# A change to a kernel

A Trainium2 kernel in raw Bass. Each change is traced through the code before it is run; then its result is given, and at the end why.

## The inputs

From the reference program:

~~~python
kernel_name = 'mk_gnn_preln_d4_gnn_r8_776d1c'
~~~

The reference program's inputs, by name, type and shape:

~~~text
x: float32 [12500, 128]
src: int32 [200000]
dst: int32 [200000]
edge_attr_128: float32 [200000, 128]
edge_attr_3: float32 [200000, 3]
edge_type_8: int32 [200000]
edge_weight: float32 [200000]
L0_gnn_bases: float32 [4, 128, 128]
L0_gnn_w_comp: float32 [8, 4]
L1_gnn_W_up0: float32 [32, 32]
L1_gnn_W_up1: float32 [32, 32]
L1_gnn_mlp_w0: float32 [8, 64]
L1_gnn_mlp_b0: float32 [64]
L1_gnn_mlp_w1: float32 [64, 64]
L1_gnn_mlp_b1: float32 [64]
L1_gnn_mlp_w2: float32 [64, 128]
L1_gnn_mlp_b2: float32 [128]
L1_gnn_W_out0: float32 [64, 32]
L1_gnn_W_out1: float32 [64, 32]
L2_gnn_Wl: float32 [128, 128]
L2_gnn_bl: float32 [128]
L2_gnn_W0: float32 [128, 128]
L2_gnn_b0: float32 [128]
L2_gnn_W2: float32 [128, 128]
L2_gnn_b2: float32 [128]
L2_gnn_gamma: float32 [128]
L2_gnn_beta: float32 [128]
L3_gnn_W1: float32 [128, 128]
L3_gnn_b1: float32 [128]
L3_gnn_W2: float32 [128, 128]
L3_gnn_b2: float32 [128]
~~~

## The kernel

This version passes the check below. Parts that the changes do not touch are left out, as marked.

~~~python
import concourse.bass as bass
from concourse import mybir
from contextlib import ExitStack
P = 128
NODES = 12500
EDGES = 200000
FEAT = 128
RELS = 8
BASES = 4
MUL = 32
CENTERS = 8
GT = 8
IG = 4
IT = GT * IG
ITS = -(-EDGES // (P * IT))
GROUPS = ITS * IG
TILES = GROUPS * GT
W = 80
UNITS = 25
NB = 4 * UNITS
NP = NB * P
KV = -(-NP // W)
ADDR_MAX = NP - W
EPS = 1e-5
COPIES = 4
# ... lines 26 to 31 stand in the diff
EARLY = dict(bases=BASES * 128, wcomp=RELS * BASES, w0=128, w0t=128, b2a=128, b2b=128, kvec=KV, iota=128, before=128)
def offsets(table):
    at, out = 0, {}
# ... lines 35 to 38 left out
RES_AT, RES_N = offsets(RES)
EARLY_AT, EARLY_N = offsets(EARLY)
EARLY_FROM = 5120
def gnn_kernel(nc, x, src, dst, srcl, dstl, etype, eweight, radii, evec, rbf, resident, early, out):
    fp32 = mybir.dt.float32
    bf16 = mybir.dt.bfloat16
    i32 = mybir.dt.int32
    ALU = mybir.AluOpType
    ACT = mybir.ActivationFunctionType
    AX = mybir.AxisListType
    MAX = bass.bass_isa.ReduceOp.max
    ds = bass.ds
# ... lines 51 to 57 stand in the diff
    drow_d = nc.dram_tensor("drow_d", [GROUPS, GT * P], i16).ap()
    sidx = nc.dram_tensor("sidx", [ITS, P, IT], i32).ap()
    accs = [nc.dram_tensor(f"acc{c}", [NP, FEAT], fp32).ap() for c in range(COPIES)]
    ctx = ExitStack()
    with ctx:
        def sb(name, shape, dt=fp32):
            return ctx.enter_context(nc.sbuf_tensor(name, shape, dt))
        def sem(name):
            return ctx.enter_context(nc.semaphore(name))
        X = sb("X", [P, NB, FEAT])
        A0 = sb("A0", [P, NP])
        A1 = sb("A1", [P, NP])
        WORK = sb("WORK", [P, 9568])
        R = sb("R", [P, RES_N])
# ... lines 72 to 83 left out
        BANK = [ctx.enter_context(nc.psum_tensor(f"BANK{b}", [P, 512], fp32)) for b in range(8)]
        def res(name, rows=P):
            a, b = RES_AT[name]
            return R[0:rows, a:b]
        def work(at, n, rows=P):
            return WORK[0:rows, at:at + n]
# ... lines 90 to 96 left out
        h1 = work(7424, 512)
        h2 = work(7936, 512)
        emb = work(8448, 512)
        scals = work(8960, 256).rearrange("p (s t m) -> p s t m", s=2, t=4)
# ... lines 101 to 106 stand in the diff
        dst_bits = work(4096 + 2 * TILES, TILES).bitcast(bf16).rearrange("p (k n) -> p k n", k=2)
        rbf_t = A0[:, 0:2048].rearrange("p (s n) -> p s n", s=2)
        srow = A0[:, 2048:3072].bitcast(i16).rearrange("p (s n) -> p s n", s=2)
        drow = A0[:, 3072:4096].bitcast(i16).rearrange("p (s n) -> p s n", s=2)
# ... lines 111 to 119 left out
        hrow = work(1024, 512).rearrange("p (s b f) -> p s b f", s=2, b=2)
        hT = work(1536, 512).rearrange("p (s b f) -> p s b f", s=2, b=2)
        trow = work(2048, 512).rearrange("p (s b f) -> p s b f", s=2, b=2)
        stat = work(2560, 6 * NB).rearrange("p (b c) -> p b c", c=6)
        rstd = work(3160, NB)
        nmr = work(3260, NB)
# ... lines 126 to 128 left out
        t0row = work(6656, 2048).rearrange("p (s n) -> p s n", s=2)
        wall = work(3712, RELS * 128)
        gmin = work(8704, GROUPS)
        base = work(8900, GROUPS)
        dmax = work(9096, 2)
        kcmp = work(9100, KV)
# ... lines 135 to 146 stand in the diff
        part_i = A1[:, 5 * TILES:6 * TILES].bitcast(i32)
        earlier = A1[:, 5 * TILES:6 * TILES]
        sidx_f = A1[:, 6 * TILES:7 * TILES]
        sidx_i = A1[:, 7 * TILES:8 * TILES].bitcast(i32)
        beforeb = A1b[:, 25088:25088 + 128]
        dstl_i = A0[0:LIN, 4 * TILES:4 * TILES + 2048].bitcast(i32)
# ... lines 153 to 169 stand in the diff
        GATHER = (0, 1, 3, 4)
        COUNTED = (0, 3)
        rows_in = {p: [sem(f"rows_in{p}{j}") for j in range(IG)] for p in GATHER}
        idx_in = [sem(f"idx_in{h}") for h in range(2)]
        sel_ready = {p: sem(f"sel_ready{p}") for p in GATHER}
        aggs = {p: sem(f"aggs{p}") for p in GATHER}
# ... lines 176 to 181 stand in the diff
        s_wsel, s_t, s_scal, s_u = (sem(n) for n in ("s_wsel", "s_t", "s_scal", "s_u"))
        emb_pad = sem("emb_pad")
        s_dstl, s_srcl, s_rows16, s_rows_out, s_sidx, s_sidx_out = (
            sem(n) for n in ("s_dstl", "s_srcl", "s_rows16", "s_rows_out", "s_sidx", "s_sidx_out"))
# ... lines 186 to 199 left out
        hrow_ok, turned, ht_ok, made, row_ok = (sem(n) for n in ("hrow_ok", "turned", "ht_ok", "made", "row_ok"))
        made0, row0_a, row0_v = sem("made0"), sem("row0_a"), sem("row0_v")
        normed, affine, keep_ok = sem("normed"), sem("affine"), sem("keep_ok")
        fin = sem("fin")
        row_out = [sem(f"row_out{s}") for s in range(2)]
        carried = sem("carried")
        credits = [(staged, 2), (projected, 2), (added, 2), (hrow_ok, 2), (turned, 2), (ht_ok, 2), (made, 2),
# ... lines 207 to 213 stand in the diff
            eng.wait_ge(s_nr, 1)
            return eng.value_load(NRI[0:1, 0:1], min_val=1, max_val=KV + 1)
        def apart(eng):
# ... lines 217 to 222 stand in the diff
        STAGED = (1, 2, 4, 5)
        HROWS = (0, 1, 2)
        ROWS = (1, 2, 3, 4, 5)
        @block.sync
# ... lines 227 to 250 stand in the diff
                    sp.wait_ge(row0_a, 2 * i + s + 3)
                    sp.wait_ge(row0_v, 2 * i + s + 3)
# ... lines 253 to 268 stand in the diff
                    for s in range(2):
                        sp.wait_ge(row_ok, units_before(k, ROWS) + 2 * i + s + 3)
                        sp.dma_start(view[ds(4 * i + 2 * s, 2)].rearrange("b p f -> p b f"), trow[:, s])\
                          .then_inc(row_out[s], 16)
# ... lines 273 to 280 left out
            def index_pass(p):
                with sp.Fori(0, nr) as r:
                    with sp.Fori(0, ITS) as i:
                        n = r * ITS + i
                        for h in range(2):
                            load_indices(p, h, i, n)
                            for k in range(2 if p == 0 else 0):
                                g = 4 * n + 2 * h + k
# ... lines 289 to 300 stand in the diff
                    load_indices(1, 0, i, n)
                    sp.wait_ge(h1_mm, 4 * n + 1)
                    sp.dma_start(emb[0:64, :], emb_d[ds(i, 1)].rearrange("a q n -> (a q) n")).then_inc(emb_in, 16)
# ... lines 304 to 311 left out
            for acc in accs:
                sp.dma_start(acc.rearrange("(p b) f -> p (b f)", p=P), A0[:, :]).then_inc(zero_out, 16)
            store_rows(2, tabs[2])
            sp.wait_ge(zero_out, 16 * COPIES)
            for s in range(2):
                sp.wait_ge(row_out[s], stored(3))
            sp.dma_start(dsts_i, dst).then_inc(s_dsts, 16)
            with sp.Fori(0, nr) as r:
                sp.wait_ge(moved[2], 2 * r + 1)
                apart(sp)
                with sp.Fori(0, ITS) as i:
                    n = r * ITS + i
                    for j in range(IG):
# ... lines 325 to 335 left out
                        sp.dma_start(drow[0:W, k], drow_d[ds(4 * i + j, 1), :].to_broadcast([W, GT * P])).then_inc(rbf_in[k], 16)
# ... lines 337 to 341 left out
            for c in range(COPIES):
                sp.wait_ge(scat[c], 16 * 2 * GROUPS * nr)
                apart(sp)
            with sp.Fori(0, UNITS) as i:
                for s in range(2):
                    sp.wait_ge(projected, units_before(3, SUMS) + 2 * i + s + 1)
# ... lines 348 to 356 left out
            for s in range(2):
                sp.wait_ge(row_out[s], stored(6))
        @block.gpsimd
        def _(pool):
            pool.wait_ge(s_gmin, 1)
            pool.partition_all_reduce(base, gmin, P, MAX).then_inc(s_gall, 1)
# ... lines 363 to 369 stand in the diff
                    for j in range(IG):
                        if j % 2 == 0:
                            pool.wait_ge(idx_in[j // 2], 16 * (2 * ITS * nr + n + 1))
                        for t in range(GT):
# ... lines 374 to 383 left out
                            pool.indirect_dma_start(accs[c], bass.IndirectOffsetOnAxis(IDX[:, j // 2, col:col + 1], 0),
                                                    ring[:, j, t, :], None, compute_op=ALU.add).then_inc(scat[c], 16)
                with pool.Fori(0, nr) as r:
# ... lines 387 to 389 left out
                    for c in range(COPIES):
                        pool.wait_ge(scat[c], 16 * 2 * GROUPS * (r + 1))
            for p in range(5):
                for s in range(2):
                    pool.wait_ge(row_out[s], stored(p + 1))
# ... lines 395 to 417 left out
                if p == 0:
                    pool.wait_ge(acc_done[0], 2 + GROUPS * nr)
                    apart(pool)
                    pool.wait_ge(s_sidx_out, 16)
                    pool.memset(A1[:, :], 0.0).then_inc(s_zero1, 1)
                if p < 4:
                    pool.wait_ge(staged, 2 + units_before(p + 2, STAGED))
                    pool.memset(A0[:, :], 0.0).then_inc(s_zero0[p + 1], 1)
        @block.scalar
        def _(act):
            act.dma_start(R[:, :], resident).then_inc(s_res, 16)
            act.wait_ge(s_res, 16)
            def root(which):
                act.wait_ge(s_var, which + 1)
                nc.scalar.activation(rstd, var, ACT.Sqrt, bias=res("eps")).then_inc(s_sd, 1)
            def degree_roots(k):
                act.wait_ge(s_deg, k + 1)
                nc.scalar.activation(DEG[:, k], DEG[:, k], ACT.Sqrt).then_inc(s_degr, 1)
            def stage_sums(k):
                halves = (A0, A1) if k == 2 else (A0,)
                with act.Fori(0, UNITS) as i:
                    for s in range(2):
                        u = units_before(k, SUMS) + 2 * i + s
                        act.wait_ge(projected, u + 1)
                        for a, half in enumerate(halves):
                            last = nc.scalar.activation(stage[:, s, a, :], half[:, ds(256 * (2 * i + s), 256)], ACT.Copy)
# ... lines 444 to 469 stand in the diff
            root(1)
            def transposed_rows(k, which):
# ... lines 472 to 486 stand in the diff
            with act.Fori(0, nr) as r:
                with act.Fori(0, ITS) as i:
                    for j in range(IG):
                        g = 4 * (r * ITS + i) + j
                        act.wait_ge(h1_mm, g + 2)
                        act.wait_ge(h2_mm, g + 1)
                        nc.scalar.activation(h1, BANK[0][:, :], ACT.Silu, bias=res("mb0")).then_inc(h1_ok, 1)
                        act.wait_ge(h2_mm, g + 2)
                        act.wait_ge(w_mm, 2 * g + 1)
                        nc.scalar.activation(h2, BANK[1][:, :], ACT.Silu, bias=res("mb1")).then_inc(h2_ok, 1)
            act.wait_ge(acc_done[1], 2 + GROUPS * nr)
# ... lines 498 to 500 left out
            def silu2(m, s):
                act.wait_ge(c_mm, m + 5)
                act.wait_ge(m_mm, m + 1)
                nc.scalar.activation(hs2[:, s], BANK[s][:, :], ACT.Silu, bias=res("cb0")).then_inc(c_ok, 1)
            def copy_m(m, s):
                act.wait_ge(m_mm, m + 3)
                act.wait_ge(msg_ok[1], m + 7)
                nc.scalar.activation(mout[:, s], BANK[2 + s][:, :], ACT.Copy).then_inc(m_cp, 1)
# ... lines 509 to 555 left out
        def _(v):
            done = [0]
            def step(ins):
                done[0] += 1
                ins.then_inc(chain, 1)
                v.wait_ge(chain, done[0])
# ... lines 562 to 573 left out
            v.tensor_reduce(dmax[:, 0:1], DREL[:, :], AX.X, ALU.max).then_inc(s_dmax, 1)
# ... lines 575 to 580 left out
            v.tensor_scalar(NRW[:, :], NRW[:, :], float(W), None, ALU.mult).then_inc(s_nr, 1)
            v.wait_ge(s_dstl, 16)
            lin = dstl_i.rearrange("p (g n) -> p g n", g=2)
            step(v.tensor_reduce(low, lin, AX.X, ALU.min))
            v.tensor_tensor(dstl_s.rearrange("p (g n) -> p g n", g=2), lin,
                            low.unsqueeze(2).to_broadcast([LIN, 2, GT * P]), ALU.subtract).then_inc(s_rows16, 1)
            v.wait_ge(s_srcl, 16)
# ... lines 588 to 594 stand in the diff
            bases = early_w("bases").rearrange("p (b f) -> p b f", b=BASES)
            for rel in range(RELS):
                m = wall[:, 128 * rel:128 * rel + 128]
# ... lines 598 to 618 left out
            v.tensor_scalar(res("woa")[32:64, :], res("woa")[32:64, :], 3.0 ** -0.5, None, ALU.mult).then_inc(s_ew, 1)
            v.wait_ge(s_cmm, 1)
            v.tensor_copy(CW[:, :], BANK[7][:, 0:128]).then_inc(s_cok, 1)
            def finish_stats(which):
                v.wait_ge(stats, LASTU * (which + 1))
                step(v.tensor_tensor(mean, stat[:, :, 1], stat[:, :, 4], ALU.add))
                step(v.tensor_tensor(dif, stat[:, :, 1], stat[:, :, 4], ALU.subtract))
                step(v.tensor_tensor(var, stat[:, :, 2], stat[:, :, 5], ALU.add))
                step(v.tensor_tensor(dif, dif, dif, ALU.mult))
                step(v.tensor_scalar(dif, dif, 0.25, None, ALU.mult))
                v.scalar_tensor_tensor(out=var, in0=var, scalar=1.0 / FEAT, in1=dif, op0=ALU.mult, op1=ALU.add)\
                 .then_inc(s_var, 1)
                v.wait_ge(s_sd, which + 1)
                step(v.reciprocal(rstd, rstd))
                v.scalar_tensor_tensor(out=nmr, in0=mean, scalar=-0.5, in1=rstd, op0=ALU.mult, op1=ALU.mult)\
                 .then_inc(s_norm, 1)
            def row_stats(rows_of, b0):
                for b in range(2):
                    at = ds(b0 + b, 1)
                    last = v.bn_stats(stat[:, at, :].rearrange("p b c -> p (b c)"), rows_of(b))
# ... lines 639 to 685 stand in the diff
                if p == 1:
                    v.wait_ge(aggs[p], 2 * g + 2)
                else:
                    v.wait_ge(aggs[p], g + 3)
                at = sel[:, j % 2]
# ... lines 691 to 697 left out
            def accumulate(p, i, j, g):
                start = v.value_load(ADDR[0:1, ds(4 * i + j, 1)], min_val=0, max_val=ADDR_MAX)
                v.wait_ge(aggs[p], 2 * g + 6 if p == 1 else g + 5)
                v.wait_ge(acc_done[p], g + 2)
                if p == 1:
                    part = A1[:, ds(start, W)]
                    v.tensor_tensor(part, part, BANK[6 + j % 2][:, 0:W], ALU.add)
                part = A0[:, ds(start, W)]
                v.tensor_tensor(part, part, BANK[4 + j % 2][:, 0:W], ALU.add).then_inc(acc_done[p], 1)
            def move_windows(p, r):
                v.wait_ge(sel_ready[p], GROUPS * (r + 1))
                v.tensor_scalar(DREL[:, :], DREL[:, :], float(W), None, ALU.subtract).then_inc(moved[p], 1)
                v.tensor_scalar(ADDR[:, :], ADDR[:, :], float(W), float(ADDR_MAX), ALU.add, ALU.min).then_inc(moved[p], 1)
            def reset_windows(p):
                v.wait_ge(moved[p], 2 * nr + 1)
                step(v.tensor_scalar(DREL[:, :], DREL[:, :], NRW[:, 0:1], None, ALU.add))
                step(v.tensor_copy(ADDR[:, :], ADDR0[:, :]))
            def plain_pass(p):
                deg = DEG[:, COUNTED.index(p)] if p in COUNTED else None
                v.wait_ge(s_zero0[p], 1)
                with v.Fori(0, nr) as r:
                    v.wait_ge(moved[p], 2 * r + 1)
                    apart(v)
                    if p in COUNTED:
                        before = COUNTED.index(p) * nr
                        v.wait_ge(deg_ok, GROUPS * (before + r) + 1)
                        apart(v)
                        v.memset(deg, 0.0).then_inc(deg_zero, 1)
                        v.wait_ge(deg_zero, before + r + 1)
                        apart(v)
                    with v.Fori(0, ITS) as i:
# ... lines 729 to 734 stand in the diff
                                v.wait_ge(hist_mm, c + 1)
                                for k, (at, wide) in enumerate(((0, P), (P, NB))):
                                    last = v.tensor_tensor(oh[:, :, at:at + wide],
# ... lines 738 to 751 left out
                            if p in COUNTED:
                                v.wait_ge(hist_mm, c + 2)
                                v.wait_ge(deg_ok, c + 1)
                                v.tensor_tensor(deg, deg, BANK[6][:, 0:NB], ALU.add).then_inc(deg_ok, 1)
# ... lines 756 to 760 left out
            def sums(k, add):
                with v.Fori(0, UNITS) as i:
                    for s in range(2):
                        u = 2 * i + s
                        v.wait_ge(projected, units_before(k, SUMS) + u + 3)
                        add(u, s)
            def add_to(k, rows, scale):
                def add(u, s):
                    both = rows[:, ds(2 * u, 2), :]
                    v.scalar_tensor_tensor(out=both, in0=BANK[s][:, 0:256].rearrange("p (b f) -> p b f", b=2), scalar=scale,
                                           in1=both, op0=ALU.mult, op1=ALU.add).then_inc(added, 1)
                    v.wait_ge(added, units_before(k, SUMS) + u + 3)
# ... lines 773 to 775 left out
            def clip_degrees(k):
                v.wait_ge(deg_ok, (k + 1) * (GROUPS * nr) + 1)
# ... lines 778 to 781 left out
            v.wait_ge(same0_ok, GROUPS * nr + 2)
# ... lines 783 to 785 left out
            v.tensor_tensor(sidx_i, sidx_f, srcs_i, ALU.add).then_inc(s_sidx, 1)
            clip_degrees(0)
            sums(1, add_to(1, X, 1.0))
            invert_roots(0)
# ... lines 790 to 810 stand in the diff
                w4 = BANK[2 + s][:, :].rearrange("p (t k m) -> p t k m", t=4, k=4)
                rows = ring[:, j, 4 * s:4 * s + 4, :]
                sc = rows[:, :, 0:32]
# ... lines 814 to 820 left out
                v.tensor_tensor(m2, vv, y, ALU.mult).then_inc(s_t, 1)
                v.wait_ge(w_mm, m + 2)
                v.tensor_tensor(scal, w4[:, :, 1], sc, ALU.mult).then_inc(s_scal, 1)
                v.wait_ge(s_t, m + 1)
                v.tensor_tensor(ubuf, m2[:, :, 0], m2[:, :, 1], ALU.add).then_inc(s_u, 1)
                v.tensor_tensor(M[:, :, 0:32], w4[:, :, 0], sc, ALU.mult)
                v.wait_ge(s_u, 2 * m + 1)
                v.tensor_tensor(ubuf, ubuf, m2[:, :, 2], ALU.add).then_inc(s_u, 1)
# ... lines 829 to 832 left out
                v.tensor_tensor(m2, vv, w4[:, :, 2].unsqueeze(2).to_broadcast([P, 4, 3, 32]), ALU.mult).then_inc(msg_ok[0], 1)
            for s in range(2):
                v.wait_ge(row_out[s], stored(2))
            v.memset(emb[64:128, :], 0.0).then_inc(emb_pad, 1)
            v.wait_ge(s_zero0[1], 1)
            v.wait_ge(s_zero1, 1)
# ... lines 839 to 845 stand in the diff
                        if j % 2 == 0:
                            v.wait_ge(y_in[j // 2], 16 * (n + 1))
# ... lines 848 to 857 stand in the diff
            finish_stats(2)
            table_rows(2)
            v.wait_ge(s_dsts, 16)
# ... lines 861 to 877 left out
            with v.Fori(0, nr) as r:
                v.wait_ge(moved[2], 2 * r + 1)
# ... lines 880 to 931 left out
            def conv_rows(k, bias):
                def add(u, s):
# ... lines 934 to 949 left out
            for k, bias in ((4, "gb1"), (5, "gb2")):
# ... lines 951 to 955 left out
                with v.Fori(0, UNITS) as i:
                    for s in range(2):
                        u = 2 * i + s
                        v.wait_ge(projected, units_before(k, SUMS) + u + 3)
                        t, rows = rows_of(u, s)
                        v.wait_ge(row_out[s], stored(k) + 16 * i)
                        if k == 4:
                            v.tensor_tensor(rows, t, DEG[:, 0, ds(2 * u, 2)].unsqueeze(2).to_broadcast([P, 2, FEAT]),
                                            ALU.mult).then_inc(row_ok, 1)
                        else:
                            v.tensor_tensor(rows, t, X[:, ds(2 * u, 2), :], ALU.add).then_inc(row_ok, 1)
        @block.tensor
        def _(pe):
            mm = nc.tensor.matmul
            ident = res("ident")
            pe.wait_ge(s_early, 16)
            mm(BANK[7][:, 0:128], early_w("w0"), early_w("w0t"), start=True, stop=True).then_inc(s_cmm, 1)
# ... lines 973 to 994 stand in the diff
                        n = r * ITS + i
                        for j in range(IG):
                            g = 4 * n + j
# ... lines 998 to 1012 left out
            def project(k):
                with pe.Fori(0, UNITS) as i:
                    for s in range(2):
# ... lines 1016 to 1023 left out
                        pe.wait_ge(staged, units_before(k, STAGED) + 2 * i + s + 3)
                        for b in range(2):
# ... lines 1026 to 1029 left out
                            elif k == 2:
                                mm(to, half, res("woa"), start=True, stop=False)
                                last = mm(to, stage[:, s, 1, 128 * b:128 * b + 128], res("wob"), start=False, stop=True)
                            else:
# ... lines 1034 to 1049 stand in the diff
            def first_hidden(n, j):
                g = 4 * n + j
                if j == 0:
                    pe.wait_ge(emb_in, 16 * (n + 1))
                pe.wait_ge(h1_ok, g + 1)
                mm(BANK[0][:, :], res("ew")[:, 128 * j:128 * j + 128], emb, start=True, stop=True).then_inc(h1_mm, 1)
            def second_hidden(g):
                pe.wait_ge(h1_ok, g + 2)
                pe.wait_ge(h2_ok, g + 1)
                mm(BANK[1][:, :], res("w1b"), h1, start=True, stop=True).then_inc(h2_mm, 1)
# ... lines 1060 to 1083 left out
            with pe.Fori(0, nr) as r:
                def turn1(n, is_last):
                    for j in range(IG):
                        g = 4 * n + j
                        more = j + 1 < IG or not is_last
                        if more:
                            second_hidden(g + 1)
                        for s in range(2):
                            sums1(j, g, s)
                            if more:
                                weights1(g + 1, s)
                            if s == 0 and (j + 2 < IG or not is_last):
                                first_hidden(n + (j + 2) // IG, (j + 2) % IG)
# ... lines 1097 to 1165 left out
def _laid_out(inputs):
# ... lines 1167 to 1175 left out
    src = edges(a["src"].astype(np.int32), NODES).reshape(ITS, IT, P).transpose(0, 2, 1)
    dst = edges(a["dst"].astype(np.int32), NODES).T
    srcl = edges(a["src"].astype(np.int32), NODES).reshape(LIN, 2 * GT * P)
    dstl = edges(a["dst"].astype(np.int32), NODES).reshape(LIN, 2 * GT * P)
# ... lines 1180 to 1189 stand in the diff
    def put(name, value, rows=slice(None)):
        lo, hi = RES_AT[name]
        res[rows, lo:hi] = value
# ... lines 1193 to 1231 left out
    def put_early(name, value):
        lo, hi = EARLY_AT[name]
# ... lines 1234 to 1259 left out
~~~

## The check

Each version is built for the chip and then run in the instruction-level simulator with its race detector on. The run must end, and the outputs must be finite and agree with the reference within bounds. A version can fail by a data race, a semaphore race, a deadlock, NaN or inf, wrong values, a read of memory that it has not written, or a refusal by the build. The simulator fills memory that was never written with NaN and refuses most reads of bytes that still belong to an earlier tile.

## Change 1, to the kernel above

~~~diff
--- before.py
+++ after.py
@@ -26,6 +26,7 @@
 SPARE = NP - P
 LIN = GROUPS // 2
 LASTU = 2 * UNITS
+X_PARTS = ((0, 24), (24, 52), (52, 76), (76, NB))
 RES = dict(wup=128, woa=128, wob=128, ew=IG * 128, w1b=128, w2p=256, w2t=128, wlt=128,
            bl=128, gamma=128, beta=128, g1=128, g2=128, gb1=128, gb2=128,
            ident=128, mb0=1, mb1=1, cb0=1, ncen=1, rowm=3, rowno=1, eps=1)
@@ -51,7 +52,7 @@
     tab0 = nc.dram_tensor("tab0", [NP * RELS, FEAT], fp32).ap()
     tabs = [tab0] + [nc.dram_tensor(f"tab{p}", [NP, FEAT], fp32).ap() for p in range(1, 5)]
     idx0 = nc.dram_tensor("idx0", [ITS, P, IT], i32).ap()
-    emb_d = nc.dram_tensor("emb_d", [2 * UNITS, 64, 512], fp32).ap()
+    emb_d = nc.dram_tensor("emb_d", [ITS, 64, 512], fp32).ap()
     y_d = nc.dram_tensor("y_d", [ITS, P, 3 * IT], fp32).ap()
     i16 = mybir.dt.int16
     srow_d = nc.dram_tensor("srow_d", [GROUPS, GT * P], i16).ap()
@@ -101,6 +102,11 @@
         ubufs = work(9216, 256).rearrange("p (s t m) -> p s t m", s=2, t=4)
         ybuf = work(9472, 96).rearrange("p (h t c) -> p h t c", h=2, c=3)
         srow0 = work(7200, 1024).bitcast(i16).rearrange("p (s n) -> p s n", s=2)
+        rbuf = work(6400, 512, 64)
+        ebuf = work(8736, 512, 64)
+        vbuf = work(9248, 3 * IT).rearrange("p (t c) -> p t c", c=3)
+        vsq = work(9248 + 3 * IT, 3 * IT).rearrange("p (t c) -> p t c", c=3)
+        vlen = work(9248 + 6 * IT, IT)
         same0 = work(8224, 512).bitcast(bf16).rearrange("p (t e) -> p t e", t=GT)
         dsts_i = work(4096, TILES).bitcast(i32)
         dpart_i = work(4096 + TILES, TILES).bitcast(i32)
@@ -135,12 +141,8 @@
         b2f = work(9264, 128)
         A1b = A1[:, :].bitcast(bf16)
         dst_i = A0[:, 0:TILES].bitcast(i32)
-        src_i = A0[:, TILES:2 * TILES].bitcast(i32)
         typ_i = A0[:, 2 * TILES:3 * TILES].bitcast(i32)
         idx_i = A0[:, 3 * TILES:4 * TILES].bitcast(i32)
-        vec = A1[:, 0:3 * TILES].rearrange("p (t c) -> p t c", c=3)
-        vsq = A1[:, 3 * TILES:6 * TILES].rearrange("p (t c) -> p t c", c=3)
-        vlen = A1[:, 6 * TILES:7 * TILES]
         ew_t = A1[:, 0:TILES]
         src_bits = A1b[:, 2 * TILES:4 * TILES].rearrange("p (k n) -> p k n", k=2)
         srcs_i = A1[:, 3 * TILES:4 * TILES].bitcast(i32)
@@ -153,17 +155,16 @@
         srcl_i = A0[0:LIN, 4 * TILES + 2048:4 * TILES + 4096].bitcast(i32)
         low = A0[0:LIN, 4 * TILES + 4096:4 * TILES + 4098]
         dstl_s = A0[0:LIN, 11000:11000 + 1024].bitcast(i16)
-        srcl_s = X[0:LIN, 90:98, :].rearrange("p b f -> p (b f)").bitcast(i16)
+        srcl_s = A1[0:LIN, 6 * TILES:6 * TILES + 1024].bitcast(i16)
         s_res = sem("s_res")
         s_early = sem("s_early")
         s_x = [sem(f"s_x{c}") for c in range(4)]
         s_dst, s_src, s_typ = sem("s_dst"), sem("s_src"), sem("s_typ")
-        s_vec, s_rad, s_ewt, s_srcs, s_dsts = (sem(n) for n in ("s_vec", "s_rad", "s_ewt", "s_srcs", "s_dsts"))
-        s_idxc, s_idx0, s_ystored, s_emb = (sem(n) for n in ("s_idxc", "s_idx0", "s_ystored", "s_emb"))
+        s_ewt, s_dsts = sem("s_ewt"), sem("s_dsts")
+        s_idxc, s_idx0 = sem("s_idxc"), sem("s_idx0")
         chain = sem("chain")
         s_gmin, s_gall, s_dmax, s_dall, s_nr = (sem(n) for n in ("s_gmin", "s_gall", "s_dmax", "s_dall", "s_nr"))
-        s_cmm, s_cok, s_wall, s_ysum, s_ysq, s_y = (sem(n) for n in ("s_cmm", "s_cok", "s_wall", "s_ysum", "s_ysq", "s_y"))
-        s_clip, s_sq, s_exp, s_embok, s_ew = (sem(n) for n in ("s_clip", "s_sq", "s_exp", "s_embok", "s_ew"))
+        s_cmm, s_cok, s_ew = sem("s_cmm"), sem("s_cok"), sem("s_ew")
         s_zero0 = [sem(f"s_zero0{p}") for p in range(5)]
         s_zero1 = sem("s_zero1")
         s_deg, s_degr = sem("s_deg"), sem("s_degr")
@@ -176,6 +177,10 @@
         acc_done = {p: sem(f"acc_done{p}") for p in GATHER}
         moved = [sem(f"moved{p}") for p in range(5)]
         oh_ready, hist_mm, deg_ok, deg_zero = (sem(n) for n in ("oh_ready", "hist_mm", "deg_ok", "deg_zero"))
+        vec_in, y_step, len_ok, root_ok, y_ok, y_out = (
+            sem(n) for n in ("vec_in", "y_step", "len_ok", "root_ok", "y_ok", "y_out"))
+        rad_in, clip_ok, square_ok, exp_ok, emb_ok, emb_out = (
+            sem(n) for n in ("rad_in", "clip_ok", "square_ok", "exp_ok", "emb_ok", "emb_out"))
         emb_in = sem("emb_in")
         y_in = [sem(f"y_in{h}") for h in range(2)]
         h1_mm, h1_ok, h2_mm, h2_ok, w_mm = (sem(n) for n in ("h1_mm", "h1_ok", "h2_mm", "h2_ok", "w_mm"))
@@ -207,7 +212,7 @@
                    (row_ok, 2), (made0, 3), (row0_a, 2), (row0_v, 2), (hist_mm, 1), (deg_ok, 1),
                    (h1_mm, 1), (h1_ok, 1), (h2_mm, 1), (h2_ok, 1), (w_mm, 1), (c_mm, 4), (c_ok, 2), (m_mm, 2),
                    (same0_ok, 2), (rows_mm, 4), (same_ok, 3), (m_cp, 2), (comb_mm, 4), (scat_ok, 2), (ring_free, IG - 1)]
-        credits += [(s, 1) for s in moved + row_out]
+        credits += [(s, 1) for s in moved + row_out + [y_out, emb_out, emb_ok]]
         credits += [(s, 4) for s in aggs.values()] + [(s, 2) for s in acc_done.values()] + [(s, 8) for s in msg_ok]
         block = ctx.enter_context(nc.Block())
         def rounds(eng):
@@ -217,6 +222,15 @@
             eng.sem_inc(carried, 1)
         def stored(k):
             return 1 + (16 * (NB // 2 + UNITS * (k - 1)) if k else 0)
+        def one_ahead(eng, first, second):
+            first(0, 0)
+            with eng.Fori(0, UNITS - 1) as i:
+                for s in range(2):
+                    first(2 * i + s + 1, 1 - s)
+                    second(2 * i + s, s)
+            first(LASTU - 1, 1)
+            second(LASTU - 2, 0)
+            second(LASTU - 1, 1)
         def units_before(k, stages):
             return LASTU * sum(1 for j in stages if j < k)
         SUMS = (1, 2, 3, 4, 5)
@@ -227,24 +241,18 @@
         def _(sp):
             sp.dma_start(dst_i, dst).then_inc(s_dst, 16)
             sp.dma_start(work(EARLY_FROM, EARLY_N), early).then_inc(s_early, 16)
-            for c in range(3):
-                sp.dma_start(X[:, 25 * c:25 * c + 25, :], x[25 * c:25 * c + 25].rearrange("b p f -> p b f"))\
-                  .then_inc(s_x[c], 16)
-            sp.dma_start(src_i.rearrange("p (i t) -> p i t", t=IT), src.rearrange("i p t -> p i t")).then_inc(s_src, 16)
-            sp.dma_start(typ_i, etype).then_inc(s_typ, 16)
-            sp.dma_start(A1[:, 0:3 * TILES], evec).then_inc(s_vec, 16)
+            for c, (lo, hi) in enumerate(X_PARTS):
+                sp.dma_start(X[:, lo:hi, :], x[lo:hi].rearrange("b p f -> p b f")).then_inc(s_x[c], 16)
             sp.dma_start(dstl_i, dstl).then_inc(s_dstl, 16)
             sp.dma_start(srcl_i, srcl).then_inc(s_srcl, 16)
+            sp.dma_start(srcs_i.rearrange("p (i t) -> p i t", t=IT), src.rearrange("i p t -> p i t")).then_inc(s_src, 16)
+            sp.dma_start(typ_i, etype).then_inc(s_typ, 16)
+            sp.dma_start(ew_t, eweight).then_inc(s_ewt, 16)
             sp.wait_ge(s_rows16, 2)
             sp.dma_start(drow_d.rearrange("(p g) n -> p (g n)", g=2), dstl_s).then_inc(s_rows_out, 16)
             sp.dma_start(srow_d.rearrange("(p g) n -> p (g n)", g=2), srcl_s).then_inc(s_rows_out, 16)
-            sp.wait_ge(s_rows_out, 32)
-            sp.dma_start(X[:, 75:100, :], x[75:100].rearrange("b p f -> p b f")).then_inc(s_x[3], 16)
             sp.wait_ge(s_idxc, 1)
             sp.dma_start(idx0.rearrange("i p t -> p i t"), idx_i.rearrange("p (i t) -> p i t", t=IT)).then_inc(s_idx0, 16)
-            sp.wait_ge(s_idx0, 16)
-            sp.wait_ge(s_nr, 1)
-            sp.dma_start(A0[:, :], radii).then_inc(s_rad, 16)
             tab0_v = tab0.rearrange("(b p r) f -> b p (r f)", p=P, r=RELS)
             with sp.Fori(0, NB // 2) as i:
                 for s in range(2):
@@ -253,16 +261,6 @@
                     sp.dma_start(tab0_v[ds(2 * i + s, 1)].rearrange("b p f -> (b p) f"), t0row[:, s])\
                       .then_inc(row_out[s], 16)
             nr = rounds(sp)
-            sp.wait_ge(s_y, 1)
-            sp.dma_start(y_d.rearrange("i p t -> p i t"), A1[:, 0:3 * TILES].rearrange("p (i t) -> p i t", t=3 * IT))\
-              .then_inc(s_ystored, 16)
-            sp.wait_ge(s_embok, 1)
-            for h in range(2):
-                sp.dma_start(emb_d[UNITS * h:UNITS * (h + 1)].rearrange("i q n -> q i n"),
-                             A1[64 * h:64 * h + 64, :].rearrange("q (i n) -> q i n", n=512)).then_inc(s_emb, 16)
-            sp.wait_ge(s_emb, 32)
-            sp.dma_start(ew_t, eweight).then_inc(s_ewt, 16)
-            sp.dma_start(srcs_i.rearrange("p (i t) -> p i t", t=IT), src.rearrange("i p t -> p i t")).then_inc(s_srcs, 16)
             def store_rows(k, table):
                 view = table.rearrange("(b p) f -> b p f", p=P)
                 with sp.Fori(0, UNITS) as i:
@@ -289,12 +287,32 @@
                                 sp.wait_ge(same0_ok, g + 1)
                                 sp.dma_start(srow0[:, k], srow_d[ds(4 * i + 2 * h + k, 1), :].to_broadcast([P, GT * P]))\
                                   .then_inc(srow0_in[k], 16)
+                            if p == 0 and h == 0:
+                                sp.wait_ge(y_out, 16 * n + 1)
+                                sp.dma_start(vbuf.rearrange("p t c -> p (t c)"), evec[:, ds(3 * IT * i, 3 * IT)])\
+                                  .then_inc(vec_in, 16)
+                                sp.wait_ge(emb_ok, n + 1)
+                                sp.dma_start(rbuf, radii[ds(i, 1)].rearrange("a q n -> (a q) n")).then_inc(rad_in, 16)
+                        if p == 0:
+                            sp.wait_ge(y_ok, n + 1)
+                            sp.dma_start(y_d[ds(i, 1)].rearrange("a p t -> (a p) t"), vbuf.rearrange("p t c -> p (t c)"))\
+                              .then_inc(y_out, 16)
+                            sp.wait_ge(emb_ok, n + 2)
+                            sp.dma_start(emb_d[ds(i, 1)].rearrange("a q n -> (a q) n"), ebuf).then_inc(emb_out, 16)
+            for s in range(2):
+                sp.wait_ge(row_out[s], stored(1))
+            sp.wait_ge(s_idx0, 16)
+            sp.wait_ge(s_rows_out, 32)
             index_pass(0)
             sp.wait_ge(s_sidx, 1)
             sp.dma_start(sidx.rearrange("i p t -> p i t"), sidx_i.rearrange("p (i t) -> p i t", t=IT)).then_inc(s_sidx_out, 16)
             store_rows(1, tabs[1])
             for s in range(2):
                 sp.wait_ge(row_out[s], stored(2))
+            sp.wait_ge(y_out, 16 * ITS * nr + 1)
+            apart(sp)
+            sp.wait_ge(emb_out, 16 * ITS * nr + 1)
+            apart(sp)
             with sp.Fori(0, nr) as r:
                 with sp.Fori(0, ITS) as i:
                     n = r * ITS + i
@@ -363,7 +381,8 @@
             pool.wait_ge(s_dmax, 1)
             pool.partition_all_reduce(dmax[:, 1:2], dmax[:, 0:1], P, MAX).then_inc(s_dall, 1)
             nr = rounds(pool)
-            pool.wait_ge(s_embok, 1)
+            pool.wait_ge(s_idx0, 16)
+            pool.wait_ge(s_rows_out, 32)
             pool.memset(A0[:, :], 0.0).then_inc(s_zero0[0], 1)
             def scatter_pass():
                 def turn2(n, is_first):
@@ -444,26 +463,30 @@
                         last.then_inc(staged, 1)
             root(0)
             act.wait_ge(s_norm, 1)
-            with act.Fori(0, UNITS) as i:
-                for s in range(2):
-                    u = 2 * i + s
-                    act.wait_ge(turned, u + 1)
-                    for b in range(2):
-                        at = ds(2 * u + b, 1)
-                        last = nc.scalar.activation(hrow[:, s, b, :], X[:, at, :].rearrange("p b f -> p (b f)"), ACT.Relu,
-                                                    bias=nmr[:, at], scale=rstd[:, at])
-                    last.then_inc(hrow_ok, 1)
-                    for b in range(2):
-                        act.wait_ge(made0, 2 * u + b + 4)
-                        act.wait_ge(row_out[b], stored(0) + 16 * u)
-                        nc.scalar.activation(t0row[:, b, 0:512], BANK[4 + 2 * b][:, :], ACT.Copy).then_inc(row0_a, 1)
+            def h_rows(k, u, s):
+                act.wait_ge(turned, units_before(k, HROWS) + u + 1)
+                for b in range(2):
+                    at = ds(2 * u + b, 1)
+                    last = nc.scalar.activation(hrow[:, s, b, :], X[:, at, :].rearrange("p b f -> p (b f)"), ACT.Relu,
+                                                bias=nmr[:, at], scale=rstd[:, at])
+                last.then_inc(hrow_ok, 1)
+            def half_rows0(u, s):
+                for b in range(2):
+                    act.wait_ge(made0, 2 * u + b + 4)
+                    act.wait_ge(row_out[b], stored(0) + 16 * u)
+                    nc.scalar.activation(t0row[:, b, 0:512], BANK[4 + 2 * b][:, :], ACT.Copy).then_inc(row0_a, 1)
+            one_ahead(act, lambda u, s: h_rows(0, u, s), half_rows0)
             nr = rounds(act)
-            act.wait_ge(s_ysum, 1)
-            nc.scalar.activation(vlen, vlen, ACT.Sqrt).then_inc(s_ysq, 1)
-            act.wait_ge(s_clip, 1)
-            nc.scalar.activation(A1[:, :], A1[:, :], ACT.Square, bias=res("ncen"), scale=float(CENTERS - 1)).then_inc(s_sq, 1)
-            act.wait_ge(s_sq, 1)
-            nc.scalar.activation(A1[:, :], A1[:, :], ACT.Exp, scale=-0.5).then_inc(s_exp, 1)
+            with act.Fori(0, nr) as r:
+                with act.Fori(0, ITS) as i:
+                    n = r * ITS + i
+                    act.wait_ge(len_ok, n + 1)
+                    nc.scalar.activation(vlen, vlen, ACT.Sqrt).then_inc(root_ok, 1)
+                    act.wait_ge(clip_ok, n + 1)
+                    nc.scalar.activation(ebuf, ebuf, ACT.Square, bias=res("ncen", 64), scale=float(CENTERS - 1))\
+                      .then_inc(square_ok, 1)
+                    act.wait_ge(square_ok, n + 1)
+                    nc.scalar.activation(ebuf, ebuf, ACT.Exp, scale=-0.5).then_inc(exp_ok, 1)
             act.wait_ge(acc_done[0], 2 + GROUPS * nr)
             stage_sums(1)
             degree_roots(0)
@@ -472,15 +495,9 @@
                 act.wait_ge(s_norm, which + 1)
                 with act.Fori(0, UNITS) as i:
                     for s in range(2):
-                        u = units_before(k, HROWS) + 2 * i + s
-                        act.wait_ge(turned, u + 1)
-                        for b in range(2):
-                            at = ds(2 * (2 * i + s) + b, 1)
-                            last = nc.scalar.activation(hrow[:, s, b, :], X[:, at, :].rearrange("p b f -> p (b f)"),
-                                                        ACT.Relu, bias=nmr[:, at], scale=rstd[:, at])
-                        last.then_inc(hrow_ok, 1)
+                        h_rows(k, 2 * i + s, s)
                         if k == 2:
-                            act.wait_ge(hrow_ok, u + 3)
+                            act.wait_ge(hrow_ok, units_before(k, HROWS) + 2 * i + s + 3)
                             nc.scalar.activation(A1[:, ds(256 * (2 * i + s), 256)],
                                                  hrow[:, s].rearrange("p b f -> p (b f)"), ACT.Copy).then_inc(keep_ok, 1)
             transposed_rows(1, 1)
@@ -588,7 +605,7 @@
             v.tensor_copy(srcl_s, srcl_i).then_inc(s_rows16, 1)
             v.wait_ge(s_src, 16)
             v.wait_ge(s_typ, 16)
-            v.scalar_tensor_tensor(out=idx_i, in0=src_i, scalar=float(RELS), in1=typ_i, op0=ALU.mult, op1=ALU.add)\
+            v.scalar_tensor_tensor(out=idx_i, in0=srcs_i, scalar=float(RELS), in1=typ_i, op0=ALU.mult, op1=ALU.add)\
              .then_inc(s_idxc, 1)
             v.wait_ge(s_nr, 1)
             nr = rounds(v)
@@ -639,47 +656,56 @@
                 last.then_inc(stats, 1)
             def x_block(c):
                 return X[:, ds(c, 1), :].rearrange("p b f -> p (b f)")
-            for c in range(4):
-                v.wait_ge(s_x[c], 16)
-            with v.Fori(0, UNITS) as i:
-                for s in range(2):
-                    c = 2 * (2 * i + s)
-                    row_stats(lambda b: x_block(c + b), c)
-            finish_stats(0)
-            with v.Fori(0, UNITS) as i:
-                for s in range(2):
-                    u = 2 * i + s
-                    v.wait_ge(turned, u + 3)
-                    v.wait_ge(made0, 2 * u + 1)
-                    v.tensor_copy(hT[:, s].rearrange("p b f -> p (b f)"), BANK[2 + s][:, 0:256]).then_inc(ht_ok, 1)
-                    for b in range(2):
-                        v.wait_ge(made0, 2 * u + b + 4)
-                        v.wait_ge(row_out[b], stored(0) + 16 * u)
-                        v.tensor_copy(t0row[:, b, 512:1024], BANK[5 + 2 * b][:, :]).then_inc(row0_v, 1)
-            v.wait_ge(s_vec, 16)
-            step(v.tensor_tensor(vsq, vec, vec, ALU.mult))
-            step(v.tensor_reduce(vlen, vsq, AX.X, ALU.add))
-            v.tensor_scalar(vlen, vlen, 1.3e-35, None, ALU.max).then_inc(s_ysum, 1)
-            v.wait_ge(s_ysq, 1)
-            step(v.tensor_scalar(vlen, vlen, 1e-12, None, ALU.add))
-            step(v.reciprocal(vlen, vlen))
-            step(v.tensor_scalar(vlen, vlen, 3.0 ** 0.5, None, ALU.mult))
-            v.tensor_tensor(vec, vec, vlen.unsqueeze(2).to_broadcast([P, TILES, 3]), ALU.mult).then_inc(s_y, 1)
-            v.wait_ge(s_rad, 16)
-            v.wait_ge(s_ystored, 16)
-            v.tensor_scalar(A1[:, :], A0[:, :], 0.0, 1.0, ALU.max, ALU.min).then_inc(s_clip, 1)
-            v.wait_ge(s_exp, 1)
-            v.scalar_tensor_tensor(out=A1[:, :], in0=A0[:, :], scalar=1.0, in1=A1[:, :], op0=ALU.is_le, op1=ALU.mult)\
-             .then_inc(s_embok, 1)
             def split_bits(ints, part, bits):
                 step(v.tensor_scalar(part, ints, P - 1, None, ALU.bitwise_and))
                 step(v.tensor_copy(bits[:, 0], part))
                 step(v.tensor_scalar(part, ints, 7, None, ALU.logical_shift_right))
                 step(v.tensor_copy(bits[:, 1], part))
-            v.wait_ge(s_srcs, 16)
             split_bits(srcs_i, part_i, src_bits)
             step(v.tensor_copy(beforeb, early_w("before")))
+            for c, (lo, hi) in enumerate(X_PARTS):
+                v.wait_ge(s_x[c], 16)
+                with v.Fori(lo // 4, hi // 4) as i:
+                    for s in range(2):
+                        c = 2 * (2 * i + s)
+                        row_stats(lambda b: x_block(c + b), c)
+            finish_stats(0)
+            def turned_rows(k, u, s):
+                v.wait_ge(turned, units_before(k, HROWS) + u + 3)
+                if k == 0:
+                    v.wait_ge(made0, 2 * u + 1)
+                else:
+                    v.wait_ge(made, units_before(k, (1, 2)) + u + 1)
+                v.tensor_copy(hT[:, s].rearrange("p b f -> p (b f)"), BANK[2 + s][:, 0:256]).then_inc(ht_ok, 1)
+            def half_rows0(u, s):
+                for b in range(2):
+                    v.wait_ge(made0, 2 * u + b + 4)
+                    v.wait_ge(row_out[b], stored(0) + 16 * u)
+                    v.tensor_copy(t0row[:, b, 512:1024], BANK[5 + 2 * b][:, :]).then_inc(row0_v, 1)
+            one_ahead(v, lambda u, s: turned_rows(0, u, s), half_rows0)
             v.wait_ge(s_ewt, 16)
+            def begin_edges(i, n):
+                v.wait_ge(vec_in, 16 * (n + 1))
+                v.tensor_tensor(vsq, vbuf, vbuf, ALU.mult).then_inc(y_step, 1)
+                v.wait_ge(y_step, 4 * n + 1)
+                v.tensor_reduce(vlen, vsq, AX.X, ALU.add).then_inc(y_step, 1)
+                v.wait_ge(y_step, 4 * n + 2)
+                v.tensor_scalar(vlen, vlen, 1.3e-35, None, ALU.max).then_inc(len_ok, 1)
+                v.wait_ge(rad_in, 16 * (n + 1))
+                v.wait_ge(emb_out, 16 * n + 1)
+                v.tensor_scalar(ebuf, rbuf, 0.0, 1.0, ALU.max, ALU.min).then_inc(clip_ok, 1)
+            def finish_edges(i, n):
+                v.wait_ge(root_ok, n + 1)
+                v.tensor_scalar(vlen, vlen, 1e-12, None, ALU.add).then_inc(y_step, 1)
+                v.wait_ge(y_step, 4 * n + 3)
+                v.reciprocal(vlen, vlen).then_inc(y_step, 1)
+                v.wait_ge(y_step, 4 * n + 4)
+                v.scalar_tensor_tensor(out=vbuf, in0=vbuf, scalar=3.0 ** 0.5,
+                                       in1=vlen.unsqueeze(2).to_broadcast([P, IT, 3]), op0=ALU.mult, op1=ALU.mult)\
+                 .then_inc(y_ok, 1)
+                v.wait_ge(exp_ok, n + 1)
+                v.scalar_tensor_tensor(out=ebuf, in0=rbuf, scalar=1.0, in1=ebuf, op0=ALU.is_le, op1=ALU.mult)\
+                 .then_inc(emb_ok, 1)
             def group_tiles(array, i, j):
                 return array[:, ds(GT * (4 * i + j), GT)]
             def select(p, i, j, g):
@@ -729,6 +755,10 @@
                         n = r * ITS + i
                         for j in range(IG):
                             g = 4 * n + j
+                            if p == 0 and j == 1:
+                                begin_edges(i, n)
+                            if p == 0 and j == 3:
+                                finish_edges(i, n)
                             if p in COUNTED:
                                 bits = src_bits if p == 0 else dst_bits
                                 c = COUNTED.index(p) * GROUPS * nr + g
@@ -790,21 +820,16 @@
             finish_stats(1)
             A1r = A1[:, :].rearrange("p (b f) -> p b f", f=FEAT)
             def table_rows(k):
-                with v.Fori(0, UNITS) as i:
-                    for s in range(2):
-                        u = units_before(k, HROWS) + 2 * i + s
-                        w = units_before(k, (1, 2)) + 2 * i + s
-                        v.wait_ge(turned, u + 3)
-                        v.wait_ge(made, w + 1)
-                        v.tensor_copy(hT[:, s].rearrange("p b f -> p (b f)"), BANK[2 + s][:, 0:256]).then_inc(ht_ok, 1)
-                        v.wait_ge(made, w + 3)
-                        v.wait_ge(row_out[s], stored(k) + 16 * i)
-                        made_v = BANK[4 + s][:, 0:256].rearrange("p (b f) -> p b f", b=2)
-                        if k == 1:
-                            ins = v.tensor_scalar(trow[:, s], made_v, float(MUL) ** -0.5, None, ALU.mult)
-                        else:
-                            ins = v.tensor_tensor(trow[:, s], made_v, res("bl").unsqueeze(1).to_broadcast([P, 2, FEAT]), ALU.add)
-                        ins.then_inc(row_ok, 1)
+                def made_rows(u, s):
+                    v.wait_ge(made, units_before(k, (1, 2)) + u + 3)
+                    v.wait_ge(row_out[s], stored(k) + 8 * (u - s))
+                    made_v = BANK[4 + s][:, 0:256].rearrange("p (b f) -> p b f", b=2)
+                    if k == 1:
+                        ins = v.tensor_scalar(trow[:, s], made_v, float(MUL) ** -0.5, None, ALU.mult)
+                    else:
+                        ins = v.tensor_tensor(trow[:, s], made_v, res("bl").unsqueeze(1).to_broadcast([P, 2, FEAT]), ALU.add)
+                    ins.then_inc(row_ok, 1)
+                one_ahead(v, lambda u, s: turned_rows(k, u, s), made_rows)
             table_rows(1)
             def messages1(i, j, s, m):
                 h, t0 = j // 2, GT * (j % 2) + 4 * s
@@ -839,7 +864,7 @@
             with v.Fori(0, nr) as r:
                 v.wait_ge(moved[1], 2 * r + 1)
                 apart(v)
-                with v.Fori(0, ITS) as i:
+                def turn1(i, is_first):
                     n = r * ITS + i
                     for j in range(IG):
                         g = 4 * n + j
@@ -848,10 +873,13 @@
                         select(1, i, j, g)
                         v.wait_ge(rows_in[1][j], 16 * GT * (n + 1))
                         messages1(i, j, 0, 2 * g)
-                        if j:
+                        if j or not is_first:
                             accumulate(1, i, j - 1, g - 1)
                         messages1(i, j, 1, 2 * g + 1)
-                    accumulate(1, i, IG - 1, 4 * n + IG - 1)
+                turn1(0, True)
+                with v.Fori(0, ITS - 1) as i:
+                    turn1(i + 1, False)
+                accumulate(1, ITS - 1, IG - 1, (r + 1) * GROUPS - 1)
                 move_windows(1, r)
             reset_windows(1)
             sums(2, add_to(2, X, 1.0 / (8.0 * 16.0)))
@@ -973,22 +1001,23 @@
             nr = rounds(pe)
             pe.wait_ge(s_res, 16)
             pe.wait_ge(s_cok, 1)
-            def turn(k, s, u):
+            def turn(k, u, s):
+                u = units_before(k, HROWS) + u
                 pe.wait_ge(hrow_ok, u + 3)
                 pe.wait_ge(ht_ok, u + 1)
                 for b in range(2):
                     last = nc.tensor.transpose(BANK[2 + s][:, 128 * b:128 * b + 128], hrow[:, s, b, :], ident)
                 last.then_inc(turned, 1)
-            with pe.Fori(0, UNITS) as i:
-                for s in range(2):
-                    u = 2 * i + s
-                    turn(0, s, u)
-                    pe.wait_ge(ht_ok, u + 3)
-                    for b in range(2):
-                        pe.wait_ge(row0_a, 2 * u + b + 1)
-                        pe.wait_ge(row0_v, 2 * u + b + 1)
-                        mm(BANK[4 + 2 * b][:, :], hT[:, s, b, :], wall[:, 0:512], start=True, stop=True)
-                        mm(BANK[5 + 2 * b][:, :], hT[:, s, b, :], wall[:, 512:1024], start=True, stop=True).then_inc(made0, 1)
+            def relations(u, s):
+                pe.wait_ge(ht_ok, u + 3)
+                for b in range(2):
+                    pe.wait_ge(row0_a, 2 * u + b + 1)
+                    pe.wait_ge(row0_v, 2 * u + b + 1)
+                    mm(BANK[4 + 2 * b][:, :], hT[:, s, b, :], wall[:, 0:512], start=True, stop=True)
+                    mm(BANK[5 + 2 * b][:, :], hT[:, s, b, :], wall[:, 512:1024], start=True, stop=True).then_inc(made0, 1)
+            one_ahead(pe, lambda u, s: turn(0, u, s), relations)
+            pe.wait_ge(row0_a, NB + 2)
+            pe.wait_ge(row0_v, NB + 2)
             def plain_pass(p):
                 with pe.Fori(0, nr) as r:
                     with pe.Fori(0, ITS) as i:
@@ -1034,16 +1063,13 @@
                                 last = mm(to, half, res("g1" if k == 4 else "g2"), start=True, stop=True)
                         last.then_inc(projected, 1)
             def table(k, weights):
-                with pe.Fori(0, UNITS) as i:
-                    for s in range(2):
-                        u = units_before(k, HROWS) + 2 * i + s
-                        w = units_before(k, (1, 2)) + 2 * i + s
-                        turn(k, s, u)
-                        pe.wait_ge(ht_ok, u + 3)
-                        pe.wait_ge(row_ok, units_before(k, ROWS) + 2 * i + s + 1)
-                        for b in range(2):
-                            last = mm(BANK[4 + s][:, 128 * b:128 * b + 128], hT[:, s, b, :], weights, start=True, stop=True)
-                        last.then_inc(made, 1)
+                def product(u, s):
+                    pe.wait_ge(ht_ok, units_before(k, HROWS) + u + 3)
+                    pe.wait_ge(row_ok, units_before(k, ROWS) + u + 1)
+                    for b in range(2):
+                        last = mm(BANK[4 + s][:, 128 * b:128 * b + 128], hT[:, s, b, :], weights, start=True, stop=True)
+                    last.then_inc(made, 1)
+                one_ahead(pe, lambda u, s: turn(k, u, s), product)
             plain_pass(0)
             project(1)
             table(1, res("wup"))
@@ -1180,10 +1206,9 @@
     etype = edges(a["edge_type_8"].astype(np.int32), 0).T
     eweight = edges(a["edge_weight"], 0).T
     evec = edges(a["edge_attr_3"], 0).transpose(1, 0, 2).reshape(P, 3 * TILES)
-    rad = np.zeros((2 * UNITS, IG, 2, 512), np.float32)
+    rad = np.zeros((ITS, 2 * IG, 512), np.float32)
     rad.reshape(-1)[:EDGES] = a["edge_weight"]
-    rad = rad.reshape(2, UNITS, IG, 2, 512).transpose(0, 2, 3, 1, 4).reshape(2 * IG * 2, UNITS * 512)
-    radii = np.repeat(rad, CENTERS, axis=0)
+    radii = np.repeat(rad, CENTERS, axis=1)
     rbf = edges(a["edge_attr_128"], 0).reshape(GROUPS, GT * P, FEAT).transpose(0, 2, 1)
     res = np.zeros((P, RES_N), np.float32)
     early = np.zeros((P, EARLY_N), np.float32)
~~~

### Trace

1. The diff in order.
 - `X_PARTS` gives 24, 28, 24 and 24 blocks. `emb_d` becomes [49, 64, 512].
 - New WORK views are `rbuf`, `ebuf`, `vbuf`, `vsq` and `vlen`. `src_i` and the A1 edge views go, and `srcl_s` moves into A1.
 - Thirteen semaphores go and twelve come, with credits of 1 for `y_out`, `emb_out` and `emb_ok`.
 - `one_ahead` is a new skew for PE, act and v in stage 0, and for PE and v in `table`.
 - sp reorders its loads, drops the bulk radii and evec work, and streams them in `index_pass(0)`.
 - pool's A0 memset waits on `s_idx0` and `s_rows_out`. act gets a per-tile root/square/exp loop.
 - v runs statistics per part, `begin_edges`/`finish_edges`, and a pass 1 with the accumulate carried across tiles.
 - The host lays `radii` out as [49, 64, 512].

2. Constants: ITS=49, GROUPS=196, TILES=1568, NB=100, LASTU=50. The parts divided by 4 give 0–6, 6–13, 13–19 and 19–25. That is 25 trips of 2, so `stats` reaches 50, which `finish_stats(0)` asks for. The inner rebinding of `c` follows the wait on `s_x[c]`, and the lambda runs at once.

3. WORK columns: `rbuf` 6400–6912, `srow0` 7200–8224, `same0` 8224–8736, `ebuf` 8736–9248, `vbuf` 9248–9344, `vsq` to 9440, `vlen` to 9472, `ybuf` from 9472. The streaming buffers are disjoint.
 - `rbuf` overlaps `t0row` (from 6656). sp waits `row_out[s] >= stored(1)` = 801, and the credit 1 plus 50 stores of 16 is exactly 801.
 - `rbuf` also covers early's iota (6336–6464) and before (6464–6592). `beforeb` is copied before v's stage 0, on which those stores depend.
 - Is iota still read from there? `dpart_i` (5664–7232) overwrites it before a later pass that also selects, so the passing code cannot be relying on it there. Its copy lies in left-out lines.
 - `gmin`, `base`, `kcmp` and `b2f` under `ebuf`/`vbuf` belong to preparation that precedes the stage.

4. A1: `ew_t` 0–1568, `src_bits` 1568–3136, `srcs_i` 4704–6272, `part_i` 7840–9408, `srcl_s` 9408–10432, `sidx_f` from 9408, `beforeb` from 12544. `srcl_s` and `sidx_f` share columns. The srow store is covered by `pool.wait_ge(s_rows_out, 32)`, then `s_zero0[0]`, which v awaits before pass 0. Both DMAs share that semaphore, but the full 32 is awaited, as the Trainium skill's DMA page demands. `srcs_i` is written by DMA and guarded by `s_src`; `split_bits` comes after that wait.

5. Could the A0 memset overtake a reader? `idx_i` is covered by `s_idx0`, and `dstl_s` by `s_rows_out`. `typ_i` is read by the instruction that raises `s_idxc`, ahead of `s_idx0`. `dst_i` was consumed before `s_nr`, which `rounds(pool)` waits for. Ordered.

6. `one_ahead` bounds: first(0); i=0 gives first 1, second 0, first 2, second 1; i=23 ends with first 48, second 47; the tail is first 49, second 48, second 49. Parities match the slots.
 - Stage 0, u=2: act needs `turned >= 3`, so transpose 0 is done. PE's turn(2) needs `ht_ok >= 3`, copy 0. v's copy needs `made0 >= 5`, which is credit 3 plus unit 0's two.
 - v copies row 1 into `hT[1]` before half_rows0(0), with `made0 >= 3` already met, and PE's relations(0) gets `ht_ok >= 3` from the copy of unit 0, without waiting for later work.
 - relations(1) needs `row0_a >= 3`, and act's half_rows0(0) follows h_rows(1), which needs only credit. No cycle.
 - Banks: transposes alternate 2 and 3, guarded by `ht_ok`; 4–7 are guarded by the row0 waits. PE's closing waits of 102 equal credit 2 plus 100, so pass 0 cannot collide with a late reader on a PSUM bank × quadrant, the case the Trainium skill's PSUM page calls an error.

7. `table(k)`: v's `turned_rows` awaits `made >= ...+u+1`, credit 2, so product u-2 has released `hT[s]`. The product awaits `row_ok >= ...+u+1`, so `BANK[4+s]` is free. `stored(k) + 8*(u-s)`: u=49, s=1 gives 384, which is 16·24 as before. act runs unskewed; h_rows(u+1) needs only turn(u-1), so PE's lead is fed.

8. Streaming, n=0: `y_out` 1 ≥ 1 and `emb_ok` 1 ≥ 1 let both loads go. v at j=1 raises `y_step` to 1 and 2, then `len_ok` 1; `emb_out` 1 ≥ 1 allows the clip. act answers with `root_ok`, and with exp after square. At j=3 v raises `y_step` to 3 and 4, then `y_ok` 1 and `emb_ok` 2. sp stores on `y_ok >= 1` and `emb_ok >= 2`. n=1: vec needs `y_out >= 17`, the store landed; rad needs `emb_ok >= 2`; clip needs `emb_out >= 17`. n=48 follows the same arithmetic; each new DMA semaphore has one transfer in flight.

9. Does sp block v? sp's h=0 loads precede the vec and rad loads, and v's j=1 needs only those. sp's h=1 `srow0` loads wait for `same0_ok` of 4n+3 and 4n+4, groups 4n and 4n+1. v's begin at j=1 needs nothing from h=1. Both h=1 loads precede the `y_ok` wait, so v can reach j=3. `load_indices` and part of v's pass body are left out; the printed lines show no dependence of tile n on indices of n+1.

10. WAR on single buffers: `vsq` is reused by v after its own semaphore `y_step`, `vlen` after the `vec_in` wait, whose load sp issues behind `y_ok`, and `rbuf` is reloaded by sp after `emb_ok`. Every read-after-write on v has a `y_step`, `root_ok` or `exp_ok` wait; the Trainium skill warns that DRAIN alone is not enough. The multiply after `root_ok` has its operands settled.

11. Handover to pass 1: `emb` (8448–8960) covers `ebuf`, `ubufs` covers `vbuf`, and `scals` covers `ebuf`. sp waits `y_out` and `emb_out >= 16*49*nr+1` before its pass-1 loads, and v's messages wait on `y_in`, so v is ordered too. The early memset touches partitions 64–127 only, off `ebuf`.

12. Pass 1: at j=0 of a later tile `accumulate(1, i, -1, g-1)` reads ADDR 4i-1, and -1 % 2 = 1 picks banks 7 and 5, as j=3 did. `select` at g needs groups through g-2, the inner pattern. The last call uses ADDR 195 and g=(r+1)·196-1, before `move_windows`. PE's `turn1` already issues weights for g+1 across tiles.

13. Host: 49·8·512 = 200704 ≥ 200000. The repeat on axis 1 gives 64 rows in the former order within each tile. evec columns 96i..96i+96 are 32 tiles of 3.

14. Removed names: `s_wall` has no printed use; a use in left-out lines cannot be excluded.

15. No printed line yields a race, cycle or wrong index. The riskiest new access is the `rbuf` load over `t0row` and early weights, closed by the waits on `stored(1)` and v's copy of `before`. The forecast is a pass, with the remaining doubt in unprinted buffers near columns 6400–6656.

Verdict before the run: it passes the check (chance of passing: 79 in 100).

### Result

The version passed the check.

## Why change 1 passed

A near version failed with a data race:

~~~text
PsumBankConflict: PSUM bank conflict (core 0): PE WRITE(BANK6) and the earlier Activation READ(BANK6) both use PSUM bank 6, partitions 0-31, and nothing orders them: the earlier instruction is Activation instruction #202 and engine PE is only synchronized with Activation instructions through #200.
Prior Instruction I-2032 : ACT Activation wait:S[row_out1]>=785 out=[dt.float32@WORK_set+7680:[[9568, 128], [1, 512]]] in=[dt.float32@BANK6_set:[[512, 128], [1, 512]], 0, 1, 0] func=ActivationFunctionType.Copy  update:S[row0_a]++1
[cut]
~~~

From that version to this one:

~~~diff
--- before.py
+++ after.py
@@ -1017,4 +1017,6 @@
                     mm(BANK[5 + 2 * b][:, :], hT[:, s, b, :], wall[:, 512:1024], start=True, stop=True).then_inc(made0, 1)
             one_ahead(pe, lambda u, s: turn(0, u, s), relations)
+            pe.wait_ge(row0_a, NB + 2)
+            pe.wait_ge(row0_v, NB + 2)
             def plain_pass(p):
                 with pe.Fori(0, nr) as r:
~~~

The delicate place is the handover from stage 0 to pass 0 on PE. `relations(49, 1)` last asks `row0_a` for 2·49+1+1 = 100. With credit 2, that covers 98 of act's 100 copies, so the copies of unit 49 may still be reading banks 4 and 6.

The near version lacks `pe.wait_ge(row0_a, NB + 2)` and its `row0_v` twin. Its message shows an act copy waiting `row_out1` at 785 = 1 + 16·49, which is unit 49, b = 1, reading `BANK6` into WORK column 7680. PE is synchronized only through #200 while the reader is #202. The PE writer is likely pass 0's histogram matmul, since v adds `BANK[6][:, 0:NB]` to `deg`; its lines are left out.

The old kernel ordered this through code now removed: act raised `s_exp` after its copies, v raised `s_embok`, and pool's A0 memset waited for it. Now that memset waits for `s_idx0` and `s_rows_out` instead, and neither follows act's copies.

The deciding rule, in the message and the Trainium skill's PSUM page, is that two engines need an order on one bank and quadrant. 102 covers every copy.

On a chip. No chip run of this version is shown, and a pass in the simulator leaves that open.

The trace in hindsight. The forecast was right. Step 6 decided it: "PE's closing waits of 102 equal credit 2 plus 100" recounts correctly and names the bank conflict that the near version met. Step 15 gave the title of riskiest access to the `rbuf` load, whereas the run shown points to these PE waits. The pass settles, for the simulator, the doubts over columns 6400–6656, over `s_wall` in step 14 and over the blocking order in step 9. Steps 3, 9 and 14 rested partly on left-out lines.

To carry over. When a change removes a chain of waits between two phases that share PSUM banks, recount the last producer's wait against the credit, and check that the next phase's first matmul waits for every reader of the bank.
